# A change to a kernel

A Trainium2 kernel in raw Bass. Each change is traced through the code before it is run; then its result is given, and at the end why.

## The inputs

From the reference program:

~~~python
kernel_name = 'mk_vit_tower_cls_d1_tok_img1024_r4_2eb281'
~~~

The reference program's inputs, by name, type and shape:

~~~text
x: float32 [16, 3, 256, 256]
cls_tok: float32 [1, 1, 256]
L0_attn_in_proj_w: float32 [768, 256]
L0_attn_in_proj_b: float32 [768]
L0_attn_out_w: float32 [256, 256]
L0_attn_out_b: float32 [256]
L0_ffn_w1: float32 [1024, 256]
L0_ffn_conv_w: float32 [1024, 1, 3]
L0_ffn_conv_b: float32 [1024]
L0_ffn_w2: float32 [256, 1024]
~~~

## The kernel

This version passes the check below. Parts that the changes do not touch are left out, as marked.

~~~python
from contextlib import ExitStack
import concourse.bass as bass
from concourse import mybir
ALU = mybir.AluOpType
ACT = mybir.ActivationFunctionType
AX = mybir.AxisListType.X
F32 = mybir.dt.float32
F16 = mybir.dt.float16
BF16 = mybir.dt.bfloat16
I32 = mybir.dt.int32
P = 128
B, CH, H, W = 16, 3, 256, 256
D = 256
S = H + 1
TOPK = 27
SCALE_SLOTS = ((), (), (0, 1), (2, 3), (4, 5, 6), (7,), (8,), (), (9, 10), (11, 12, 13), (14, 15), ())
TAKE_SLOTS = ((), (), (), (0, 1), (2, 3), (4, 5, 6), (7,), (), (8,), (9, 10), (11, 12, 13), (14, 15))
SILU_SLOTS = (6, 9)
TILE_SLOTS = tuple((2 * k, 2 * k + 1) for k in range(8)) + ((),)
TAIL_SILU = (5, 8)
GB = 4
GROUPS = B // GB
BLK = P // GB
ROWS = H // BLK
ROW9 = ROWS + 1
PAIRS = ROWS // 2
PADW = W + 2
SLOTS = 32
HEADS, HD = 16, 16
HEADS_HALF = HEADS // 2
FF = 1024
FT = FF // P
DT = D // P
HI_MASK = -4096
QGRID = 1.5 * 2.0 ** 11
RGRID = 1.5 * 2.0 ** 12
ROUND = 1.5 * 2.0 ** 23
TINY = 1e-36
EPS = 1e-5
C_IDENT, C_IOTA, C_MEAN, C_MEANC, C_ONES = 0, 128, 256, 384, 512
C_MASKH = 640
C_COL = C_MASKH + HEADS_HALF
K_NRGRID, K_TINY, K_ROWBASE, K_KEEP, K_FIRST, K_EPS = range(6)
C_WIDTH = C_COL + 6
# ... lines 45 to 54 left out
    c[:, C_ONES:C_ONES + P] = 1.0
    c[:, C_MASKH:C_MASKH + HEADS_HALF] = p[:, None] // HD == np.arange(HEADS_HALF)[None]
    c[:, C_COL + K_NRGRID] = -RGRID
    c[:, C_COL + K_TINY] = TINY
    c[:, C_COL + K_ROWBASE] = SLOTS * p + SLOTS - 1
    c[:, C_COL + K_KEEP] = p % SLOTS != SLOTS - 1
    c[:, C_COL + K_FIRST] = p % BLK == 0
    c[:, C_COL + K_EPS] = EPS
    return c
class Chain:
    def __init__(self, eng, sem, base=0, lag=0):
        self.eng, self.sem, self.base, self.lag, self.n = eng, sem, base, lag, 0
    def __call__(self, ins):
        self.n += 1
        ins.then_inc(self.sem, 1)
        if self.n > self.lag:
            self.eng.wait_ge(self.sem, self.base + self.n - self.lag)
    def all(self):
        self.eng.wait_ge(self.sem, self.base + self.n)
    def row(self, f):
        if f == 1:
            self.all()
def tower_kernel(nc, x, cls_tok, w_in, b_qk, b_v, w_out, b_out, w1, conv_w, conv_b, w2, const, out):
    U_STEPS = 60
    NORM_STEPS = 50
    G_STEPS = 40
    TILE_STEPS = 30
    QUANT_STEPS = FT
    IMG_IN = 16 * (CH + 2) * GB
    OUT_DONE = 16 * (GB + 1)
    with ExitStack() as ctx:
        def sb(name, shape, dt=F32):
            return ctx.enter_context(nc.sbuf_tensor(name, shape, dt))
        def sem(name):
            return ctx.enter_context(nc.semaphore(name))
        banks = [ctx.enter_context(nc.psum_tensor(f"bank{i}", [P, 512], F32)) for i in range(8)]
        cst = sb("cst", [P, C_WIDTH])
        ident = cst[:, C_IDENT:C_IDENT + P]
        iota = cst[:, C_IOTA:C_IOTA + P]
        ones = cst[:, C_ONES:C_ONES + P]
        mask_h = cst[:, C_MASKH:C_MASKH + HEADS_HALF]
        def col(k, n=P):
            return cst[0:n, C_COL + k:C_COL + k + 1]
        identb = sb("identb", [P, P], BF16)
        img = sb("img", [P, CH, ROWS + 2, PADW])
        h9 = sb("h9", [P, ROW9, D])
        ycls = sb("ycls", [P, 1, D])
        out9 = sb("out9", [P, ROW9, D])
# ... lines 103 to 125 left out
        def arena(name, words):
            mem, used = sb(name, [P, words]), [0]
            def take(n):
                used[0] += n
                assert used[0] <= words, (name, used)
                return mem[:, used[0] - n:used[0]]
            def again():
                used[0] = 0
            return take, again
        take, again = arena("arena1", 18 * CH * W)
        tmp = [[take(CH * W).rearrange("p (c w) -> p c w", c=CH) for _ in range(7)] for _ in range(2)]
# ... lines 137 to 147 left out
        qtokT = take(DT * P).rearrange("p (t n) -> p t n", t=DT)
        qT = take(DT * P).rearrange("p (t n) -> p t n", t=DT)
        onecls = take(P)
        kT = take(2 * DT * S).rearrange("p (f t n) -> p f t n", f=2, t=DT)
        V = take(2 * 2 * D).rearrange("p (f t n) -> p f t n", f=2, t=2)
        qbd = take(DT * HEADS_HALF * SLOTS).rearrange("p (t h q) -> p t h q", t=DT, q=SLOTS)
        attn = take(4 * S).rearrange("p (g n) -> p g n", g=4)
        attnT = take(2 * 2 * 2 * P).rearrange("p (f t n) -> p f t n", f=2, t=2)
        attnT2 = take(2 * 2 * P).rearrange("p (f n) -> p f n", f=2)
        ctxm = take(DT * HEADS_HALF * SLOTS).rearrange("p (t h q) -> p t h q", t=DT, q=SLOTS)
        ctxT = take(DT * P).rearrange("p (t n) -> p t n", t=DT)
        osel = qtokT.rearrange("p t n -> p (t n)")
        sm = take(4 * 4).rearrange("p (k g) -> p k g", k=4)
        again()
        f4 = take(FT * ROW9 * P).rearrange("p (t j b r) -> p t j b r", t=FT, j=ROW9, b=GB)
        def fq_tile(t):
            room = f4[:, t - 1, :, :, :].rearrange("p j b r -> p (j b r)") if t else xT.rearrange("p t b n -> p (t b n)")
            return room[:, 0:ROW9 * P // 2].bitcast(BF16)
        gpad = sb("gpad", [P, 4, S + 2])
        ydw = xT.rearrange("p t b n -> p (t b) n")
        clsT = sb("clsT", [P, DT])
        vcls = sb("vcls", [1, D])
        idle = sb("idle", [P, 48])
        rowB = sb("rowB", [P, GB, S])
        zq = sb("zq", [P, ROW9, D], BF16)
        fmax = zq[:, :, :].rearrange("p r d -> p (r d)").bitcast(F32).rearrange("p (j b r) -> p j b r", j=ROW9, b=GB)
        s2B = fmax
        zT = sb("zT", [P, DT, GB, S], BF16)
        def diagonal(t, k):
            if t < 4:
                room, first = win.rearrange("p t n -> p (t n)"), 0
            elif t < 7:
                room, first = onehotT.rearrange("p r n -> p (r n)"), 4
            else:
                room, first = wout.rearrange("p t n -> p (t n)"), 7
            at = (t - first) * 3 + k
            return room[:, at * P:(at + 1) * P]
        def y_row(j):
            return y8[:, j, :] if j < ROWS else ycls[:, 0, :]
        e_dram = nc.dram_tensor("e_dram", [P, ROWS], F32).ap()
        s_dram = nc.dram_tensor("s_dram", [P, ROWS], F32).ap()
        c_dram = nc.dram_tensor("c_dram", [P, 1], F32).ap()
        ec_dram = nc.dram_tensor("ec_dram", [1, 1], F32).ap()
        table_in = sem("table_in")
        const_in = sem("const_in")
        w1_in, w2_in = sem("w1_in"), sem("w2_in")
        img_in = sem("img_in")
        pads_zero = sem("pads_zero")
        vstep_u = sem("vstep_u"); vstep = sem("vstep"); vstep0 = sem("vstep0")
        maxsq = sem("maxsq"); squares2 = sem("squares2")
        gpad_zero = sem("gpad_zero")
        vnorm = sem("vnorm"); vtiles = sem("vtiles"); vquant = sem("vquant")
        h_saved = sem("h_saved")
        diagonals = sem("diagonals")
        conv_psum = sem("conv_psum"); conv_taken = sem("conv_taken")
        weights_in = sem("weights_in")
        vcls_psum = sem("vcls_psum"); sum2 = sem("sum2"); mean2 = sem("mean2")
        gy_ready = sem("gy_ready"); gx_ready = sem("gx_ready"); mags = sem("mags")
        edge_moved = sem("edge_moved")
        maxima = sem("maxima"); recips = sem("recips")
        quot = sem("quot"); qgrid = sem("qgrid")
        ratio = sem("ratio"); rgrid = sem("rgrid"); hisq = sem("hisq")
        resid = sem("resid"); residsq = sem("residsq")
        arg = sem("arg"); halfrecip = sem("halfrecip")
        root16 = sem("root16"); root16sq = sem("root16sq")
        rstep = sem("rstep"); rstepsq = sem("rstepsq")
        root_in = sem("root_in"); root_seed = sem("root_seed")
        wabs = sem("wabs"); wsum = sem("wsum")
        root2 = sem("root2")
        ctxT_ready = sem("ctxT_ready")
        d_ready = sem("d_ready"); squares = sem("squares")
        y_ready = sem("y_ready"); e_ready = sem("e_ready")
        e_out = sem("e_out"); erow_in = sem("erow_in")
        slots_ready = sem("slots_ready"); slots_out = sem("slots_out"); slot9_in = sem("slot9_in")
        onehot_ready = sem("onehot_ready")
        yT_psum = sem("yT_psum"); yT_taken = sem("yT_taken")
        clsT_psum = sem("clsT_psum"); clsT_taken = sem("clsT_taken")
        qtok_psum = sem("qtok_psum"); qtok_taken = sem("qtok_taken")
        mean_psum = sem("mean_psum")
        q_psum = sem("q_psum"); q_taken = sem("q_taken")
        ohT_psum = sem("ohT_psum"); ohT_taken = sem("ohT_taken")
        k_psum = sem("k_psum"); k_taken = sem("k_taken")
        v_psum = sem("v_psum"); v_taken = sem("v_taken")
        qbd_ready = sem("qbd_ready")
        score_psum = sem("score_psum"); score_max = sem("score_max")
        exps = sem("exps"); attn_ready = sem("attn_ready")
        attnT_psum = sem("attnT_psum"); attnT_taken = sem("attnT_taken")
        ctx_psum = sem("ctx_psum"); ctx_taken = sem("ctx_taken")
        osel_psum = sem("osel_psum"); osel_ready = sem("osel_ready")
        res_psum = sem("res_psum"); res_taken = sem("res_taken")
        zq_ready = sem("zq_ready"); zT_psum = sem("zT_psum"); zT_taken = sem("zT_taken")
        diag_ready = sem("diag_ready"); row_psum = sem("row_psum"); row_taken = sem("row_taken")
        g_psum = sem("g_psum")
# ... lines 241 to 247 left out
        def load_images(queue, g, batches=range(GB)):
            for b in batches:
                lo = b * BLK
                body = x[bass.ds((g * GB + b) * CH, CH), :, :].rearrange("c (p r) w -> p c r w", r=ROWS)
                for c in range(CH):
                    queue.dma_start(img[lo:lo + BLK, c, 1:ROWS + 1, 1:W + 1], body[:, c]).then_inc(img_in, 16)
# ... lines 254 to 259 left out
        def _(sp):
            def load_weights():
                sp.dma_start(win[:, :, :], w_in.rearrange("(t p) n -> p t n", p=P)).then_inc(weights_in, 16)
                sp.dma_start(wout[:, :, :], w_out.rearrange("(t p) n -> p t n", p=P)).then_inc(weights_in, 16)
            sp.dma_start(cst[:, :], const).then_inc(table_in, 16)
            sp.dma_start(h9[:, ROWS, :], cls_tok[0:1, :].to_broadcast([P, D])).then_inc(const_in, 16)
            sp.wait_ge(pads_zero, 1)
            load_images(sp, 0, range(0, GB, 2))
            sp.dma_start(stage.rearrange("p (t n) -> p t n", t=DT),
                         w1.rearrange("(t p) n -> p t n", p=P)).then_inc(w1_in, 16)
            sp.dma_start(stage2.rearrange("p (t n) -> p t n", t=FT),
                         w2.rearrange("(t p) n -> p t n", p=P)).then_inc(w2_in, 16)
            load_weights()
            sp.dma_start(bin_col[:, :], b_qk).then_inc(const_in, 16)
            sp.dma_start(bv_row[:, :], b_v[0:1, :].to_broadcast([P, D])).then_inc(const_in, 16)
            sp.dma_start(bo_row[:, :], b_out[0:1, :].to_broadcast([P, D])).then_inc(const_in, 16)
            sp.dma_start(cw[:, :, :], conv_w).then_inc(const_in, 16)
            sp.dma_start(cb[:, :], conv_b).then_inc(const_in, 16)
            def group(g, first=False, last=False):
                if not last:
                    sp.wait_ge(gx_ready, g * (2 * PAIRS) + 2 * PAIRS)
                    load_images(sp, g + 1)
                if not first:
                    sp.wait_ge(f_ready, g * GB)
                    load_weights()
                if first:
                    sp.wait_ge(e_ready, 1)
                    sp.dma_start(ec_dram, e9[0:1, ROWS:ROW9]).then_inc(e_out, 16)
                    sp.wait_ge(e_out, 16)
                    sp.dma_start(topk[:, 0, 0:1], ec_dram.to_broadcast([GB, 1])).then_inc(erow_in, 16)
                sp.wait_ge(e_ready, g + 1)
                sp.dma_start(e_dram, e9[:, 0:ROWS]).then_inc(e_out, 16)
                sp.wait_ge(e_out, g * 16 + 32)
                sp.dma_start(topk[:, 0, 1:S], e_dram.rearrange("(b r) j -> b (r j)", b=GB)).then_inc(erow_in, 16)
                if not first:
                    store(g - 1)
                sp.wait_ge(slots_ready, g + 1)
                sp.dma_start(s_dram.rearrange("(b r) j -> b (r j)", b=GB), topk[:, 4, 1:S]).then_inc(slots_out, 16)
                if not first:
                    sp.wait_ge(out_done, g * OUT_DONE)
                sp.dma_start(c_dram.rearrange("(b r) o -> b (r o)", b=GB), clsslot[:, :]).then_inc(slots_out, 16)
                sp.wait_ge(slots_out, g * 32 + 32)
                sp.dma_start(slot9[:, 0:ROWS], s_dram).then_inc(slot9_in, 16)
                sp.dma_start(slot9[:, ROWS:ROW9], c_dram).then_inc(slot9_in, 16)
            def store(g):
                sp.wait_ge(out_ready, g + 1)
                for b in range(GB):
                    sp.dma_start(out[bass.ds(g * GB + b, 1), 1:S, :].rearrange("o (p r) d -> (o p) r d", r=ROWS),
                                 out9[b * BLK:(b + 1) * BLK, 0:ROWS, :]).then_inc(out_done, 16)
                sp.dma_start(out[bass.ds(g * GB, GB), 0, :], out9[0:P:BLK, ROWS, :]).then_inc(out_done, 16)
            group(0, first=True)
            with sp.Fori(1, GROUPS - 1) as g:
                group(g)
            group(GROUPS - 1, last=True)
            store(GROUPS - 1)
            sp.wait_ge(out_done, GROUPS * OUT_DONE)
        @block.gpsimd
        def _(pool):
            for edge_col in (0, PADW - 1):
                nc.gpsimd.memset(img[:, :, :, edge_col:edge_col + 1], 0.0)
            for edge_line in (0, ROWS + 1):
                ins = nc.gpsimd.memset(img[:, :, edge_line, 1:W + 1], 0.0)
            ins.then_inc(pads_zero, 1)
        @block.vector
        def _(dve):
            v = nc.vector
            settled = [0]
            def settle():
                settled[0] += 1
                v.memset(idle[:, settled[0]:settled[0] + 1], 0.0)
            def bc(a, n):
                return a.unsqueeze(2).to_broadcast([a.shape[0], a.shape[1], n])
            def hi(out_, in_):
                return v.tensor_scalar(out_.bitcast(I32), in_.bitcast(I32), HI_MASK, None, ALU.bitwise_and)
            def tt(o, a, b, op):
                return v.tensor_tensor(o, a, b, op)
            def stt(o, a, s, b, op0, op1):
                return v.scalar_tensor_tensor(out=o, in0=a, scalar=s, in1=b, op0=op0, op1=op1)
            def ordered_sum(step, rows, src, width, o, ready=None):
                a, b2, c2, d2 = (red[:, 0:rows, k0:k0 + n] for k0, n in ((0, 16), (16, 8), (24, 4), (28, 2)))
                if width == 16:
                    step(v.tensor_reduce(a[:, :, 0:16], src.rearrange("p r (k l) -> p r l k", l=16), AX, ALU.add))
                    f = a.rearrange("p r (m s l) -> p r m s l", m=2, s=2)
                    for m in range(2):
                        step(tt(b2[:, :, 4 * m:4 * m + 4], f[:, :, m, 0, :], f[:, :, m, 1, :], ALU.add))
                    step(tt(c2[:, :, 0:4], b2[:, :, 0:4], b2[:, :, 4:8], ALU.add))
                else:
                    step(v.tensor_reduce(a[:, :, 0:8], src.rearrange("p r (w k) -> p r w k", k=32), AX, ALU.add))
                    step(tt(c2[:, :, 0:4], a[:, :, 0:4], a[:, :, 4:8], ALU.add))
                step(tt(d2[:, :, 0:2], c2[:, :, 0:4:2], c2[:, :, 1:4:2], ALU.add))
                ins = tt(o.unsqueeze(2), d2[:, :, 0:1], d2[:, :, 1:2], ALU.add)
                if ready is None:
                    step(ins)
                else:
                    ins.then_inc(ready, 1)
            def exact_root(step, val, o, n_root, ready=None):
                rows = val.shape[1]
                r, hr, sh, sl, t = (small[:, k, 0:rows] for k in range(8, 13))
                dve.wait_ge(root_seed, n_root)
                step(v.reciprocal(hr, o))
                step(v.tensor_scalar(hr, hr, 0.5, None, ALU.mult))
                step(hi(sh, o))
                step(tt(sl, o, sh, ALU.subtract))
                step(tt(t, sh, sh, ALU.mult))
                step(tt(r, val, t, ALU.subtract))
                step(stt(t, sh, 2.0, sl, ALU.mult, ALU.mult))
                step(tt(r, r, t, ALU.subtract))
                step(tt(t, sl, sl, ALU.mult))
                step(tt(r, r, t, ALU.subtract))
                step(tt(r, r, hr, ALU.mult))
                ins = tt(o, o, r, ALU.add)
                if ready is None:
                    step(ins)
                else:
                    ins.then_inc(ready, 1)
            def rows_of(rows):
                return [a[:, 0:rows, :] for a in ln]
            def norm_mean(step, rows):
                mean = small[:, 0, 0:rows]
                ordered_sum(step, rows, h9[:, 0:rows, :], 16, mean)
                step(v.tensor_scalar(mean, mean, -1.0 / D, None, ALU.mult))
            def norm_variance(step, rows, n_root):
                d, q, qh, ql = rows_of(rows)
                mean, var = small[:, 0, 0:rows], small[:, 1, 0:rows]
                for j in range(rows):
                    v.tensor_scalar(d[:, j, :], h9[:, j, :], mean[:, j:j + 1], None, ALU.add).then_inc(d_ready, 1)
                dve.wait_ge(squares, n_root)
                ordered_sum(step, rows, q, 8, var)
                v.tensor_scalar(var, var, 1.0 / D, EPS, ALU.mult, ALU.add).then_inc(root_in, 1)
            def norm_rows(step, rows, n_root, before_y=None):
                d, q, qh, ql = rows_of(rows)
                mean, var, sd, rsd, sdh, sdl, ssq, nrsd = (small[:, k, 0:rows] for k in range(8))
                def rows_stt(o, a, s, b, op1):
                    for j in range(rows):
                        ins = stt(o[:, j, :], a[:, j, :], s[:, j:j + 1], b[:, j, :], ALU.mult, op1)
                    step(ins)
                exact_root(step, var, sd, n_root)
                step(v.reciprocal(rsd, sd))
                step(v.tensor_scalar(nrsd, rsd, -1.0, None, ALU.mult))
                step(hi(sdh, sd))
                step(tt(sdl, sd, sdh, ALU.subtract))
                for j in range(rows):
                    ins = v.tensor_scalar(q[:, j, :], d[:, j, :], rsd[:, j:j + 1], None, ALU.mult)
# ... lines 403 to 415 left out
                exact_root(step, ssq, e9[:, 0:rows], n_root + 1, e_ready)
            def px(row, w):
                return img[:, :, bass.ds(row, 1), w:w + W].rearrange("p c o w -> p c (o w)")
            def edge_row(o, row):
                return stt(o, px(row, 1), 2.0, px(row, 0), ALU.mult, ALU.add)
            def magnitude_rows(g, i, slot):
                n2 = (g * PAIRS + i) * 2
                u = Chain(dve, vstep_u, (g * PAIRS + i) * U_STEPS, lag=1)
                F = range(2)
                for f in F:
                    u(edge_row(edge[:, 2 + f], 2 * i + f + 2))
                for f in F:
                    gy = tmp[f][1]
                    u(tt(gy, px(2 * i + f, 2), edge[:, 2 + f], ALU.subtract))
                for f in F:
                    gy = tmp[f][1]
                    u(tt(gy, edge[:, f], gy, ALU.add))
                for f in F:
                    gy = tmp[f][1]
                    u.row(f)
                    tt(gy, gy, px(2 * i + f + 2, 2), ALU.subtract).then_inc(gy_ready, 1)
                slot(-2)
                for f in F:
                    u(stt(tmp[f][0], px(2 * i + f + 1, 2), 2.0, px(2 * i + f, 0), ALU.mult, ALU.subtract))
                for f in F:
                    u(stt(tmp[f][2], px(2 * i + f + 1, 0), -2.0, px(2 * i + f, 2), ALU.mult, ALU.add))
                slot(-1)
                for f in F:
                    u(tt(tmp[f][2], tmp[f][2], px(2 * i + f + 2, 0), ALU.subtract))
                for f in F:
                    u(tt(tmp[f][0], tmp[f][0], tmp[f][2], ALU.add))
                for f in F:
                    u.row(f)
                    tt(tmp[f][0], tmp[f][0], px(2 * i + f + 2, 2), ALU.add).then_inc(gx_ready, 1)
                slot(0)
                for f in F:
                    a, b, mx = tmp[f][0:3]
                    dve.wait_ge(mags, n2 + f + 1)
                    tt(mx, a, b, ALU.max).then_inc(maxima, 1)
                for f in F:
                    a, b, mx, mn = tmp[f][0:4]
                    u(tt(mn, a, b, ALU.min))
                for f in F:
                    mx, mn, mh = tmp[f][2:5]
                    dve.wait_ge(maxima, n2 + f + 1)
                    u(hi(mh, mx))
                for f in F:
                    mx, mn, mh, ml = tmp[f][2:6]
                    u(tt(ml, mx, mh, ALU.subtract))
                slot(1)
                for f in F:
                    a, b, mx, mn, mh, ml, t = tmp[f]
                    dve.wait_ge(recips, n2 + f + 1)
                    u(tt(b, mx, t, ALU.mult))
                for f in F:
                    a, b, mx, mn, mh, ml, t = tmp[f]
                    u(stt(a, b, -2.0, t, ALU.add, ALU.mult))
                for f in F:
                    a, b, mx, mn, mh, ml, t = tmp[f]
                    u.row(f)
                    tt(b, mn, a, ALU.mult).then_inc(quot, 1)
                slot(2)
                for f in F:
                    a, b, mx, mn, mh, ml, t = tmp[f]
                    dve.wait_ge(qgrid, n2 + f + 1)
                    u(stt(t, b, -QGRID, mh, ALU.add, ALU.mult))
                for f in F:
                    a, b, mx, mn, mh, ml, t = tmp[f]
                    u(tt(t, mn, t, ALU.subtract))
                for f in F:
                    a, b, mx, mn, mh, ml, t = tmp[f]
                    u(stt(ml, b, -QGRID, ml, ALU.add, ALU.mult))
                for f in F:
                    a, b, mx, mn, mh, ml, t = tmp[f]
                    u(tt(t, t, ml, ALU.subtract))
                for f in F:
                    a, b, mx, mn, mh, ml, t = tmp[f]
                    u(tt(t, t, a, ALU.mult))
                for f in F:
                    a, b, mx, mn, mh, ml, t = tmp[f]
                    u.row(f)
                    stt(b, b, -QGRID, t, ALU.add, ALU.subtract).then_inc(ratio, 1)
                slot(3)
                for f in F:
                    a, b, mx, uu = tmp[f][0:4]
                    dve.wait_ge(rgrid, n2 + f + 1)
                    stt(a, uu, -RGRID, b, ALU.add, ALU.subtract).then_inc(resid, 1)
                for f in F:
                    a, b, mx, uu, hsq, lsq, t = tmp[f]
                    dve.wait_ge(resid, n2 + f + 1)
                    u(stt(t, uu, -RGRID, a, ALU.add, ALU.mult))
                slot(4)
                for f in F:
                    a, b, mx, uu, hsq, lsq, t = tmp[f]
                    dve.wait_ge(residsq, n2 + f + 1)
                    u(stt(t, t, -2.0, lsq, ALU.mult, ALU.add))
                for f in F:
                    a, b, mx, uu, hsq, lsq, t = tmp[f]
                    u.row(f)
                    stt(b, hsq, 1.0, t, ALU.add, ALU.add).then_inc(arg, 1)
                slot(5)
                for f in F:
                    rsq, b, mx, y0 = tmp[f][0:4]
                    dve.wait_ge(halfrecip, n2 + f + 1)
                    stt(sh16[:, f], b, 2.0, y0, ALU.mult, ALU.mult).then_inc(root16, 1)
                slot(6)
                for f in F:
                    rsq, b = tmp[f][0:2]
                    dve.wait_ge(root16sq, n2 + f + 1)
                    u(tt(rsq, b, rsq, ALU.subtract))
                for f in F:
                    rsq, b, mx, y0, x1 = tmp[f][0:5]
                    u(tt(x1, rsq, y0, ALU.mult))
                for f in F:
                    x1, s1 = tmp[f][4:6]
                    u(tt(s1, sh16[:, f], x1, ALU.add))
                for f in F:
                    s1, xp = tmp[f][5:7]
                    u.row(f)
                    tt(xp, s1, sh16[:, f], ALU.subtract).then_inc(rstep, 1)
                for f in F:
                    x1, s1, xp = tmp[f][4:7]
                    dve.wait_ge(rstep, n2 + f + 1)
                    u(stt(x1, sh16[:, f], 2.0, xp, ALU.mult, ALU.mult))
                for f in F:
                    rsq, x1 = tmp[f][0], tmp[f][4]
                    u(tt(rsq, rsq, x1, ALU.subtract))
                slot(7)
                for f in F:
                    rsq, xsq = tmp[f][0:2]
                    dve.wait_ge(rstepsq, n2 + f + 1)
                    u(tt(rsq, rsq, xsq, ALU.subtract))
                for f in F:
                    rsq, b, mx, y0 = tmp[f][0:4]
                    u(tt(rsq, rsq, y0, ALU.mult))
                for f in F:
                    rsq, s1 = tmp[f][0], tmp[f][5]
                    u(tt(rsq, s1, rsq, ALU.add))
                for f in F:
                    rsq, b, mx = tmp[f][0:3]
                    u(tt(rsq, mx, rsq, ALU.mult))
                slot(8)
                for f in F:
                    rsq, t = tmp[f][0], tmp[f][6]
                    u(tt(t[:, 0, :], rsq[:, 0, :], rsq[:, 1, :], ALU.add))
                for f in F:
                    rsq, t = tmp[f][0], tmp[f][6]
                    u(tt(h9[:, bass.ds(2 * i + f, 1), :].rearrange("p o w -> p (o w)"), t[:, 0, :], rsq[:, 2, :], ALU.add))
                u.all()
                dve.wait_ge(edge_moved, n2 + 2)
                settle()
                assert u.n == U_STEPS, u.n
            def ffn_tiles(w, gf, j, k):
                if k == 0:
                    dve.wait_ge(row_taken, gf * 3 + 3)
                conv, scale = TILE_SLOTS[k - 1] if k > 0 else (), TILE_SLOTS[k]
                nt = (gf * GB + 2 * j) * FT
                for tap in (0, 2):
                    for i in conv:
                        t = i % FT
                        yd, gp = (ydw, ydw_odd)[i // FT][:, t, :], gpad[:, i % 4, tap:tap + S]
                        if tap == 0:
                            dve.wait_ge(mid_ready, 2 * j * FT + i + 1)
                            w(stt(yd, gp, cw[:, t, tap:tap + 1], yd, ALU.mult, ALU.add))
                            if len(conv) == 1:
                                w.all()
                        else:
                            if t == FT - 1:
                                w.all()
                            ins = stt(yd, gp, cw[:, t, tap:tap + 1], yd, ALU.mult, ALU.add)
                            if t == FT - 1:
# ... lines 587 to 589 left out
                for i in scale:
# ... lines 591 to 593 left out
                    tt(gpad[:, i % 4, 1:S + 1], (A0, A1, B0, B1)[i % 4][:, 0:S],
                       rowB[:, bass.ds(2 * j + i // FT, 1), :].rearrange("p o n -> p (o n)"), ALU.mult).then_inc(gd_ready, 1)
            def ffn_scale(gf, j, k):
                if k == 0:
                    dve.wait_ge(row_taken, gf * 3 + 3)
                nt = (gf * GB + 2 * j) * FT
                for i in SCALE_SLOTS[k + 2]:
                    if i >= 4:
                        dve.wait_ge(conv_psum, nt + i - 3)
                    dve.wait_ge(g_psum, nt + i + 1)
                    tt(gpad[:, i % 4, 1:S + 1], (A0, A1, B0, B1)[i % 4][:, 0:S],
                       rowB[:, bass.ds(2 * j + i // FT, 1), :].rearrange("p o n -> p (o n)"), ALU.mult).then_inc(gd_ready, 1)
            def hidden_maxima(gf, b):
                dve.wait_ge(f_ready, gf * GB + b + 1)
                return v.tensor_reduce(fmax[:, :, bass.ds(b, 1), :].rearrange("p j o r -> p j (o r)"),
                                       f4[:, :, :, bass.ds(b, 1), :].rearrange("p t j o r -> p j (o r) t"), AX, ALU.max,
                                       apply_absolute_value=True)
            def ffn_quantize(step, gf, batches, meanwhile_1, meanwhile_2):
                am, sc, dq = small2[:, 0, :], small2[:, 1, :], small2[:, 2, :]
                for b in batches:
                    ins = hidden_maxima(gf, b)
                ins.then_inc(fmax_ready, 1)
                meanwhile_1()
                for k in range(3):
                    dve.wait_ge(fmaxT_psum, gf * 3 + k + 1)
                    bank = (T0, T1, C0)[k]
                    nr = (4, 4, 1)[k]
                    v.tensor_reduce(am[:, 4 * k:4 * k + nr], bank[:, 0:nr * P].rearrange("p (r n) -> p r n", n=P),
                                    AX, ALU.max).then_inc(fmaxT_taken, 1)
                dve.wait_ge(fmaxT_taken, gf * 3 + 3)
                step(v.tensor_scalar(am, am, 1e-5, None, ALU.max))
                step(v.reciprocal(sc, am))
                step(v.tensor_scalar(sc, sc, 127.0, None, ALU.mult))
                step(v.tensor_scalar(dq, am, alpha[:, 1:2], None, ALU.mult))
                tt(onehot[:, :, :], ident.unsqueeze(1).to_broadcast([P, ROW9, P]), bc(sc, P), ALU.mult).then_inc(diag2_ready, 1)
                meanwhile_2()
                dve.wait_ge(row2_taken, gf * 3 + 3)
                u = Chain(dve, vquant, gf * QUANT_STEPS, lag=1)
                f3 = f4.rearrange("p t j b r -> p t (j b r)")
                for t in range(FT + 1):
                    if t < FT:
                        u(tt(f3[:, t, :], f3[:, t, :], s2B.rearrange("p j b r -> p (j b r)"), ALU.mult))
                    else:
                        u.all()
                    if t > 0:
                        if t > 1:
                            dve.wait_ge(fq_ready, gf * FT + t - 1)
                        v.tensor_scalar(fq_tile(t - 1), f3[:, t - 1, :], ROUND, ROUND,
                                        ALU.add, ALU.subtract).then_inc(fq_ready, 1)
                assert u.n == QUANT_STEPS, u.n
            def ffn_result(step, gf):
                dq = small2[:, 2, :]
                for k in range(5):
                    dve.wait_ge(o_psum, gf * 5 + k + 1)
                    r0, r1 = 2 * k, min(2 * k + 2, ROW9)
                    for r in range(r0, r1):
                        ins = stt(out9[:, r, :], (A0, A1, C0, C1, B0)[k][:, (r - r0) * D:(r - r0 + 1) * D],
                                  dq[:, r:r + 1], out9[:, r, :], ALU.mult, ALU.add)
                    ins.then_inc(o_taken, 1)
                dve.wait_ge(o_taken, gf * 5 + 5)
                v.memset(small[:, 15, 0:1], 0.0).then_inc(out_ready, 1)
                dve.wait_ge(out_ready, gf + 1)
                settle()
# ... lines 657 to 685 left out
            def selected_tokens(step, g):
                dve.wait_ge(qtok_psum, g + 1)
                v.tensor_copy(qtokT, C0[:, 0:DT * P].rearrange("p (t n) -> p t n", t=DT)).then_inc(qtok_taken, 1)
            def values(step, g, b):
                dve.wait_ge(v_psum, g * GB + b + 1)
                tt(V[:, b % 2], B0[:, :].rearrange("p (t n) -> p t n", t=2),
                   bv_row[:, :].unsqueeze(1).to_broadcast([P, 2, D]), ALU.add).then_inc(v_taken, 1)
            def queries(step, g, b):
                if b == 0:
                    dve.wait_ge(q_taken, g * 2 + 2)
                else:
                    dve.wait_ge(score_psum, (g * GB + b) * 4)
                for t in range(DT):
                    ins = tt(qbd[:, t, :, :],
                             qT[:, t, b * SLOTS:(b + 1) * SLOTS].unsqueeze(1).to_broadcast([P, HEADS_HALF, SLOTS]),
                             bc(mask_h, SLOTS), ALU.mult)
                ins.then_inc(qbd_ready, 1)
# ... lines 703 to 709 left out
            def attention_weights(step, g, b):
                nb = g * GB + b
                dve.wait_ge(exps, nb * 4 + 4)
                step(v.reciprocal(sm[:, 3, :], sm[:, 2, :]))
                for hg in range(4):
                    v.tensor_scalar(attn[:, hg, :], attn[:, hg, :], sm[:, 3, hg:hg + 1], None, ALU.mult).then_inc(attn_ready, 1)
# ... lines 716 to 725 left out
            def attend(step, g):
                dve.wait_ge(osel_psum, g + 1)
                step(stt(osel, A0[:, 0:D], col(K_KEEP), bo_row[:, :], ALU.mult, ALU.add))
                dve.wait_ge(mean_psum, g + 1)
                stt(osel, A1[:, 0:D], 1.0 / S, osel, ALU.mult, ALU.add).then_inc(osel_ready, 1)
                for k in range(5):
                    dve.wait_ge(res_psum, g * 5 + k + 1)
                    r0, r1 = 2 * k, min(2 * k + 2, ROW9)
                    tt(out9[:, r0:r1, :], (A1, B0, B1, C0, C1)[k][:, 0:(r1 - r0) * D].rearrange("p (r n) -> p r n", n=D),
                       out9[:, r0:r1, :], ALU.add).then_inc(res_taken, 1)
                z = ln[0]
                total, nmean, sq, rms, rstd, am, sc, dq = (token[:, k, :] for k in range(8))
                dve.wait_ge(sum2, g + 1)
                v.tensor_scalar(nmean, total, -1.0 / D, None, ALU.mult).then_inc(mean2, 1)
                dve.wait_ge(mean2, g + 1)
                for row in range(ROW9):
                    ins = v.tensor_scalar(z[:, row, :], out9[:, row, :], nmean[:, row:row + 1], None, ALU.add)
                step(ins)
                step(v.tensor_reduce(am, z, AX, ALU.max, apply_absolute_value=True))
                dve.wait_ge(root2, g + 1)
                step(v.reciprocal(rstd, rms))
                step(tt(am, am, rstd, ALU.mult))
                step(v.tensor_scalar(am, am, 1e-5, None, ALU.max))
                step(v.reciprocal(sc, am))
                step(stt(sc, sc, 127.0, rstd, ALU.mult, ALU.mult))
                step(v.tensor_scalar(dq, am, alpha[:, 0:1], None, ALU.mult))
                for row in range(ROW9):
                    ins = v.tensor_scalar(z[:, row, :], z[:, row, :], sc[:, row:row + 1], ROUND, ALU.mult, ALU.add)
                step(ins)
                v.tensor_scalar(zq[:, :, :], z, ROUND, None, ALU.subtract).then_inc(zq_ready, 1)
                tt(diag[:, :, :], ident.unsqueeze(1).to_broadcast([P, ROW9, P]), bc(dq, P), ALU.mult).then_inc(diag_ready, 1)
                dve.wait_ge(zq_ready, g + 1)
            def norm_tokens(step, g, rows, before_y=None):
                norm_rows(step, rows, g * 2 + 1, before_y)
                dve.wait_ge(e_ready, g + 1)
            def first_rows(step, g):
                dve.wait_ge(img_in, g * IMG_IN + IMG_IN)
                for f in range(2):
                    step(edge_row(edge[:, f], f))
                settle()
            def slots_0(step, g):
                def slot(k):
                    if k == -2:
                        select(step, g)
                    if k == -1:
                        values(step, g, 0)
                        slots_to_onehots(step, g)
                    if k == 0: selected_tokens(step, g)
                    if k == 1: queries(step, g, 0)
                    if k == 2: score_maxima(step, g, 0)
                    if k == 3:
                        attention_weights(step, g, 0)
                        values(step, g, 1)
                        queries(step, g, 1)
                    if k == 6: context(step, g, 0)
                    if k == 7: score_maxima(step, g, 1)
                    if k == 8:
                        attention_weights(step, g, 1)
                        values(step, g, 2)
                        queries(step, g, 2)
                        dve.wait_ge(h_saved, g + 1)
                return slot
            def slots_1(step, g):
                def slot(k):
                    if k == -1: context(step, g, 1)
                    if k == 1: score_maxima(step, g, 2)
                    if k == 2:
                        attention_weights(step, g, 2)
                        values(step, g, 3)
                        queries(step, g, 3)
                    if k == 4: context(step, g, 2)
                    if k == 5: score_maxima(step, g, 3)
                    if k == 7: attention_weights(step, g, 3)
                    if k == 8: context(step, g, 3)
                return slot
            norm_step = Chain(dve, vnorm)
            first_rows(norm_step, 0)
            with dve.Fori(0, PAIRS) as i:
                magnitude_rows(0, i, lambda k: None)
            step = Chain(dve, vstep0)
            dve.wait_ge(table_in, 16)
            dve.wait_ge(const_in, 16 * 6)
            step(v.tensor_copy(identb[:, :], ident))
            step(v.tensor_scalar(bo_row[:, :], bo_row[:, :], col(K_KEEP), None, ALU.mult))
            step(v.memset(ones_row, 1.0))
            for k, (raw, width, dst) in enumerate(((stage, FF, w1q), (stage2, D, w2q))):
                dve.wait_ge((w1_in, w2_in)[k], 16)
                v.tensor_reduce(alpha[:, k:k + 1], raw, AX, ALU.add, apply_absolute_value=True).then_inc(wabs, 1)
            for k, (raw, dst) in enumerate(((stage, w1q), (stage2, w2q))):
                a = alpha[:, k:k + 1]
                dve.wait_ge(wsum, k + 1)
                step(v.tensor_scalar(a, (C0, C1)[k][:, 0:1], 1.0 / (FF * D), 1e-5, ALU.mult, ALU.max))
                step(v.reciprocal(small[:, 0, 0:1], a))
                step(v.tensor_scalar(raw, raw, small[:, 0, 0:1], ROUND, ALU.mult, ALU.add))
                step(v.tensor_scalar(raw, raw, ROUND, -1.0, ALU.subtract, ALU.max))
                step(v.tensor_scalar(dst.rearrange("p t n -> p (t n)"), raw, 1.0, None, ALU.min))
            step(v.tensor_scalar(alpha[:, :], alpha[:, :], 1.0 / 127.0, None, ALU.mult))
            v.memset(gpad[:, :, :], 0.0).then_inc(gpad_zero, 1)
            dve.wait_ge(gpad_zero, 1)
            norm_mean(norm_step, ROW9)
            norm_variance(norm_step, ROW9, 1)
            norm_tokens(norm_step, 0, ROW9)
            dve.wait_ge(vcls_psum, 1)
            norm_step(tt(vcls[:, :], C0[0:1, 0:D], bv_row[0:1, :], ALU.add))
            settle()
            assert norm_step.n == NORM_STEPS + 1, norm_step.n
            with dve.Fori(1, GROUPS) as g:
                gl = g - 1
                norm_step = Chain(dve, vnorm, g * NORM_STEPS + 1)
                step = Chain(dve, vstep, gl * G_STEPS)
                first_rows(norm_step, g)
                magnitude_rows(g, 0, slots_0(step, gl))
                magnitude_rows(g, 1, slots_1(step, gl))
                attend(step, gl)
                settle()
                with dve.Fori(0, 2) as j:
                    magnitude_rows(g, 2 + j, lambda k: ffn_scale(gl, j, k))
                ffn_quantize(step, gl, range(GB), lambda: norm_mean(norm_step, ROWS),
                             lambda: norm_variance(norm_step, ROWS, g * 2 + 1))
                norm_tokens(norm_step, g, ROWS, lambda: dve.wait_ge(o_psum, gl * 5 + 5))
                ffn_result(step, gl)
                assert (norm_step.n, step.n) == (NORM_STEPS, G_STEPS), (norm_step.n, step.n)
            gl = GROUPS - 1
            step = Chain(dve, vstep, gl * G_STEPS)
            values(step, gl, 0)
            select(step, gl)
            slots_to_onehots(step, gl)
            selected_tokens(step, gl)
            queries(step, gl, 0)
            for b in range(GB):
                score_maxima(step, gl, b)
                if b < GB - 1:
                    values(step, gl, b + 1)
                    queries(step, gl, b + 1)
                attention_weights(step, gl, b)
                context(step, gl, b)
            dve.wait_ge(h_saved, gl + 1)
            attend(step, gl)
            settle()
            with dve.Fori(0, 2) as j:
                w = Chain(dve, vtiles, j * TILE_STEPS, lag=1)
# ... lines 867 to 870 left out
                settle()
            ffn_quantize(step, gl, range(1, GB, 2), lambda: None, lambda: None)
            ffn_result(step, gl)
        @block.scalar
        def _(act):
# ... lines 876 to 888 left out
            def magnitude_rows(g, i, slot):
                n2 = (g * PAIRS + i) * 2
                F = range(2)
                for f in F:
                    b = tmp[f][1]
                    act.wait_ge(gy_ready, n2 + f + 1)
                    s.activation(b, b, ACT.Abs)
                for f in F:
# ... lines 897 to 899 left out
                for f in F:
                    a = tmp[f][0]
                    act.wait_ge(gx_ready, n2 + f + 1)
                    s.activation(a, a, ACT.Abs).then_inc(mags, 1)
                slot(0)
                for f in F:
                    mx, t = tmp[f][2], tmp[f][6]
                    act.wait_ge(maxima, n2 + f + 1)
                    s.activation(t, mx, ACT.Square).then_inc(maxsq, 1)
                for f in F:
                    t = tmp[f][6]
                    act.wait_ge(maxsq, n2 + f + 1)
                    s.activation(t, t, ACT.Abs_reciprocal_sqrt, bias=col(K_TINY)).then_inc(recips, 1)
                slot(1)
                for f in F:
                    b = tmp[f][1]
                    act.wait_ge(quot, n2 + f + 1)
                    s.activation(b, b, ACT.Copy, bias=QGRID, scale=-1.0).then_inc(qgrid, 1)
                slot(2)
                for f in F:
                    b, uu = tmp[f][1], tmp[f][3]
                    act.wait_ge(ratio, n2 + f + 1)
                    s.activation(uu, b, ACT.Copy, bias=RGRID).then_inc(rgrid, 1)
                for f in F:
                    uu, hsq = tmp[f][3:5]
                    act.wait_ge(rgrid, n2 + f + 1)
                    s.activation(hsq, uu, ACT.Square, bias=col(K_NRGRID)).then_inc(hisq, 1)
                for f in F:
                    a, lsq = tmp[f][0], tmp[f][5]
                    act.wait_ge(resid, n2 + f + 1)
                    s.activation(lsq, a, ACT.Square).then_inc(residsq, 1)
                slot(3)
                slot(4)
                for f in F:
                    b, y0 = tmp[f][1], tmp[f][3]
                    act.wait_ge(arg, n2 + f + 1)
                    s.activation(y0, b, ACT.Abs_reciprocal_sqrt, scale=4.0).then_inc(halfrecip, 1)
                slot(5)
                for f in F:
                    rsq = tmp[f][0]
                    act.wait_ge(root16, n2 + f + 1)
                    s.activation(rsq, sh16[:, f], ACT.Square).then_inc(root16sq, 1)
                slot(6)
                for f in F:
                    xsq, xp = tmp[f][1], tmp[f][6]
                    act.wait_ge(rstep, n2 + f + 1)
                    s.activation(xsq, xp, ACT.Square).then_inc(rstepsq, 1)
                slot(7)
                slot(8)
                slot(9)
            def silu(gf, b, half, yd=ydw):
                fb = f4[:, :, :, bass.ds(b, 1), :].rearrange("p t j o r -> p t j (o r)")
                s.activation(fb[:, :, 0:ROWS, :], yd[:, :, 1:S].rearrange("p t (r j) -> p t j r", j=ROWS), ACT.Silu)
                s.activation(fb[:, :, ROWS, :], yd[:, :, 0:1].to_broadcast([P, FT, BLK]), ACT.Silu).then_inc(f_ready, 1)
# ... lines 954 to 1001 left out
            def queries(g):
                for t in range(DT):
                    act.wait_ge(q_psum, g + 1)
                    s.activation(qT[:, t, :], C1[:, t * P:(t + 1) * P], ACT.Identity,
                                 bias=bin_col[:, t:t + 1]).then_inc(q_taken, 1)
                for k in range(3):
                    nr = (4, 4, 1)[k]
                    act.wait_ge(ohT_psum, g * 3 + k + 1)
                    s.activation(onehotT[:, 4 * k:4 * k + nr, :],
                                 (T0, T1, B1)[k][:, 0:nr * P].rearrange("p (r n) -> p r n", n=P),
                                 ACT.Copy).then_inc(ohT_taken, 1)
# ... lines 1013 to 1030 left out
            def save_tokens(g):
                act.wait_ge(slot9_in, g * 32 + 32)
                s.activation(out9[:, :, :], h9[:, :, :], ACT.Copy).then_inc(h_saved, 1)
            def attend(g):
                total, nmean, sq, rms = (token[:, k, :] for k in range(4))
                for k in range(5):
                    act.wait_ge(res_taken, g * 5 + k + 1)
                    for row in range(2 * k, min(2 * k + 2, ROW9)):
                        ins = s.activation(ln[1][:, row, :], out9[:, row, :], ACT.Copy, accum_out=total[:, row:row + 1])
                ins.then_inc(sum2, 1)
                act.wait_ge(mean2, g + 1)
                for row in range(ROW9):
                    ins = s.activation(ln[2][:, row, :], out9[:, row, :], ACT.Square, bias=nmean[:, row:row + 1],
                                       accum_out=sq[:, row:row + 1])
                ins.then_inc(squares2, 1)
                act.wait_ge(squares2, g + 1)
# ... lines 1047 to 1068 left out
            def slots_0(g):
                def slot(k):
                    if k == -2: keys(g, 0)
                    if k == 0: queries(g)
                    if k == 2: exponentials(g, 0)
                    if k == 3: keys(g, 1)
                    if k == 4: weights_transposed(g, 0)
                    if k == 6: save_tokens(g)
                    if k == 7: exponentials(g, 1)
                    if k == 8:
                        weights_transposed(g, 1)
                        keys(g, 2)
                return slot
            def slots_1(g):
                def slot(k):
                    if k == 1: exponentials(g, 2)
                    if k == 2: weights_transposed(g, 2)
                    if k == 3: keys(g, 3)
                    if k == 6: exponentials(g, 3)
                    if k == 8: weights_transposed(g, 3)
                return slot
# ... lines 1090 to 1092 left out
            with act.Fori(0, PAIRS) as i:
                magnitude_rows(0, i, lambda k: None)
            act.wait_ge(const_in, 16 * 6)
            norm_squares(lambda j: ln[0][:, j, :], d_ready, 0, ROW9)
            norm_roots(0, ROW9)
            for t in range(DT):
                act.wait_ge(clsT_psum, t + 1)
                s.activation(clsT[:, t:t + 1], (A0, A1)[t][:, 0:1], ACT.Copy).then_inc(clsT_taken, 1)
            tokens_transposed(0)
            with act.Fori(1, GROUPS) as g:
                gl = g - 1
                magnitude_rows(g, 0, slots_0(gl))
# ... lines 1105 to 1107 left out
                with act.Fori(0, 2) as j:
                    magnitude_rows(g, 2 + j, lambda k: ffn_take(gl, j, k))
                norm_squares(lambda j: ln[0][:, j, :], d_ready, g, ROWS)
                ffn_scales(gl)
                norm_roots(g, ROWS)
                tokens_transposed(g)
            gl = GROUPS - 1
            keys(gl, 0)
            queries(gl)
# ... lines 1117 to 1129 left out
        def _(pe):
# ... lines 1131 to 1308 left out
            transposed(0)
            with pe.Fori(1, GROUPS) as g:
                attention(g - 1)
                feed_forward(g - 1, convolve=True)
                transposed(g, g * 5)
            attention(GROUPS - 1)
            feed_forward(GROUPS - 1, convolve=False)
def build(nc, arrays):
    def inp(name, shape):
        return nc.dram_tensor(name, shape, F32, kind="ExternalInput").ap()
    args = [inp(n, a.shape) for n, a in arrays.items()]
    out = nc.dram_tensor("out", (B, S, D), F32, kind="ExternalOutput").ap()
    tower_kernel(nc, *args, out)
# ... lines 1322 to 1326 left out
    def lay(a, shape=None, t=False):
        a = np.asarray(a)
        a = a.T if t else a.reshape(shape)
        return np.ascontiguousarray(a)
# ... lines 1331 to 1349 left out
~~~

## The check

Each version is built for the chip and then run in the instruction-level simulator with its race detector on. The run must end, and the outputs must be finite and agree with the reference within bounds. A version can fail by a data race, a semaphore race, a deadlock, NaN or inf, wrong values, a read of memory that it has not written, or a refusal by the build. The simulator fills memory that was never written with NaN and refuses most reads of bytes that still belong to an earlier tile.

## Change 1, to the kernel above

~~~diff
--- before.py
+++ after.py
@@ -75,7 +75,7 @@
         if f == 1:
             self.all()
 def tower_kernel(nc, x, cls_tok, w_in, b_qk, b_v, w_out, b_out, w1, conv_w, conv_b, w2, const, out):
-    U_STEPS = 60
+    U_STEPS = 54
     NORM_STEPS = 50
     G_STEPS = 40
     TILE_STEPS = 30
@@ -168,6 +168,7 @@
         clsT = sb("clsT", [P, DT])
         vcls = sb("vcls", [1, D])
         idle = sb("idle", [P, 48])
+        poolmark = sb("poolmark", [P, 2])
         rowB = sb("rowB", [P, GB, S])
         zq = sb("zq", [P, ROW9, D], BF16)
         fmax = zq[:, :, :].rearrange("p r d -> p (r d)").bitcast(F32).rearrange("p (j b r) -> p j b r", j=ROW9, b=GB)
@@ -214,6 +215,7 @@
         root_in = sem("root_in"); root_seed = sem("root_seed")
         wabs = sem("wabs"); wsum = sem("wsum")
         root2 = sem("root2")
+        hypots = sem("hypots"); row_sums = sem("row_sums"); half_sums = sem("half_sums")
         ctxT_ready = sem("ctxT_ready")
         d_ready = sem("d_ready"); squares = sem("squares")
         y_ready = sem("y_ready"); e_ready = sem("e_ready")
@@ -320,6 +322,19 @@
             for edge_line in (0, ROWS + 1):
                 ins = nc.gpsimd.memset(img[:, :, edge_line, 1:W + 1], 0.0)
             ins.then_inc(pads_zero, 1)
+            for f in range(2):
+                nc.gpsimd.memset(poolmark[:, f:f + 1], 0.0).then_inc(row_sums, 1)
+            n = 0
+            for g in range(GROUPS):
+                if g > 0:
+                    pool.wait_ge(h_saved, g)
+                for row in range(ROWS):
+                    hyp = tmp[row % 2][0]
+                    n += 1
+                    pool.wait_ge(hypots, n)
+                    nc.gpsimd.tensor_tensor(hyp[:, 0, :], hyp[:, 0, :], hyp[:, 1, :], ALU.add).then_inc(half_sums, 1)
+                    pool.wait_ge(half_sums, n)
+                    nc.gpsimd.tensor_tensor(h9[:, row, :], hyp[:, 0, :], hyp[:, 2, :], ALU.add).then_inc(row_sums, 1)
         @block.vector
         def _(dve):
             v = nc.vector
@@ -374,8 +389,9 @@
                     ins.then_inc(ready, 1)
             def rows_of(rows):
                 return [a[:, 0:rows, :] for a in ln]
-            def norm_mean(step, rows):
+            def norm_mean(step, rows, g):
                 mean = small[:, 0, 0:rows]
+                dve.wait_ge(row_sums, g * ROWS + ROWS + 2)
                 ordered_sum(step, rows, h9[:, 0:rows, :], 16, mean)
                 step(v.tensor_scalar(mean, mean, -1.0 / D, None, ALU.mult))
             def norm_variance(step, rows, n_root):
@@ -436,6 +452,7 @@
                     tt(gy, gy, px(2 * i + f + 2, 2), ALU.subtract).then_inc(gy_ready, 1)
                 slot(-2)
                 for f in F:
+                    dve.wait_ge(row_sums, n2 + f + 1)
                     u(stt(tmp[f][0], px(2 * i + f + 1, 2), 2.0, px(2 * i + f, 0), ALU.mult, ALU.subtract))
                 for f in F:
                     u(stt(tmp[f][2], px(2 * i + f + 1, 0), -2.0, px(2 * i + f, 2), ALU.mult, ALU.add))
@@ -553,14 +570,9 @@
                     u(tt(rsq, s1, rsq, ALU.add))
                 for f in F:
                     rsq, b, mx = tmp[f][0:3]
-                    u(tt(rsq, mx, rsq, ALU.mult))
+                    u.row(f)
+                    tt(rsq, mx, rsq, ALU.mult).then_inc(hypots, 1)
                 slot(8)
-                for f in F:
-                    rsq, t = tmp[f][0], tmp[f][6]
-                    u(tt(t[:, 0, :], rsq[:, 0, :], rsq[:, 1, :], ALU.add))
-                for f in F:
-                    rsq, t = tmp[f][0], tmp[f][6]
-                    u(tt(h9[:, bass.ds(2 * i + f, 1), :].rearrange("p o w -> p (o w)"), t[:, 0, :], rsq[:, 2, :], ALU.add))
                 u.all()
                 dve.wait_ge(edge_moved, n2 + 2)
                 settle()
@@ -783,7 +795,6 @@
                         attention_weights(step, g, 1)
                         values(step, g, 2)
                         queries(step, g, 2)
-                        dve.wait_ge(h_saved, g + 1)
                 return slot
             def slots_1(step, g):
                 def slot(k):
@@ -822,7 +833,7 @@
             step(v.tensor_scalar(alpha[:, :], alpha[:, :], 1.0 / 127.0, None, ALU.mult))
             v.memset(gpad[:, :, :], 0.0).then_inc(gpad_zero, 1)
             dve.wait_ge(gpad_zero, 1)
-            norm_mean(norm_step, ROW9)
+            norm_mean(norm_step, ROW9, 0)
             norm_variance(norm_step, ROW9, 1)
             norm_tokens(norm_step, 0, ROW9)
             dve.wait_ge(vcls_psum, 1)
@@ -836,11 +847,12 @@
                 first_rows(norm_step, g)
                 magnitude_rows(g, 0, slots_0(step, gl))
                 magnitude_rows(g, 1, slots_1(step, gl))
+                dve.wait_ge(row_sums, g * ROWS + 6)
                 attend(step, gl)
                 settle()
                 with dve.Fori(0, 2) as j:
                     magnitude_rows(g, 2 + j, lambda k: ffn_scale(gl, j, k))
-                ffn_quantize(step, gl, range(GB), lambda: norm_mean(norm_step, ROWS),
+                ffn_quantize(step, gl, range(GB), lambda: norm_mean(norm_step, ROWS, g),
                              lambda: norm_variance(norm_step, ROWS, g * 2 + 1))
                 norm_tokens(norm_step, g, ROWS, lambda: dve.wait_ge(o_psum, gl * 5 + 5))
                 ffn_result(step, gl)
~~~

### Trace

1. The diff, hunk by hunk.
 - `U_STEPS` goes from 60 to 54 (base of semaphore `vstep_u`).
 - A new SBUF tensor `poolmark` [P, 2] F32.
 - New semaphores `hypots`, `row_sums`, `half_sums`.
 - GpSimd, after `pads_zero`: two memsets that raise `row_sums`, then 32 unrolled row bodies that read and write `tmp[row % 2][0]` and write `h9[:, row, :]`.
 - `norm_mean` takes `g` and waits on `row_sums`.
 - `magnitude_rows`: a `row_sums` wait before the first write of `tmp[f][0]`; the product now raises `hypots`; four VectorE adds go.
 - `slots_0` loses `dve.wait_ge(h_saved, g + 1)`.
 - Both `norm_mean` callers pass a group, and `dve.wait_ge(row_sums, g * ROWS + 6)` comes before `attend`.

2. Step count. Six `u(...)` calls go per pair: the product twice, the channel-0/1 sum twice, the `h9` sum twice. 60 − 6 = 54, so `assert u.n == U_STEPS` and the base `(g * PAIRS + i) * U_STEPS` agree. `u.row(f)` adds nothing to `u.n`.

3. Do the product's inputs stand complete? For f=0 the product reads `rsq` from `u(tt(rsq, s1, rsq, ALU.add))`. With lag 1, the wait after the f=1 add demands n − 1, which covers the f=0 add. For f=1, `u.row(1)` calls `all()`. Both reads are ordered by a semaphore; the Trainium skill says that the DRAIN after each VectorE op does not make a same-engine read-after-write safe.

4. Values of `row_sums`. The memsets give 2. After R rows in total it is 2 + R. Pair i of group g has `n2 = (g*PAIRS+i)*2` and waits for `n2 + f + 1`.
 - g=0, i=0: 1 and 2, met by the memsets.
 - g=0, i=1: 3 and 4, meaning rows 0 and 1 are summed.
 - g=2, i=0: n2=16, so 17 and 18; 2+15 and 2+16 mean rows 14 and 15 of the global count are done.
 - g=3, i=3: n2=30, so 31 and 32, rows 28 and 29 done.
 Each wait is for the previous user of the same `tmp[f][0]`. The final value is 34.

5. GpSimd side. `n` runs 1..32; VectorE raises `hypots` in f order 0, 1 per pair, so n=1 is `tmp[0][0]`, n=2 is `tmp[1][0]`, and n=32 is `tmp[1][0]`: `row % 2` equals f. The in-place add raises `half_sums`, and `pool.wait_ge(half_sums, n)` precedes the second add, which reads it. Each of the three semaphores has one incrementing engine and is never cleared. Every wait names one point in that engine's sequence, so no different increment can satisfy it out of turn.

6. Is the operand legal? `nc.gpsimd.tensor_tensor` has F32 SBUF operands [P, 256] only, with no PSUM. The argument order is that of `v.tensor_tensor(o, a, b, op)`. The addition remains (ch0 + ch1) + ch2 in fp32, as in the removed code; the skill's GPSIMD page says the ordinary elementwise path computes in fp32. Values therefore hold.

7. The product is no longer counted in `u`; does anything overwrite `mx` = `tmp[f][2]` while it is still read? `u.all()` at the pair's end no longer covers the product. The next pair first writes `tmp[f][1]` and `edge`, which the product does not touch. The write to `tmp[f][2]` comes after both `row_sums` waits, and row f's sum follows its `hypots`. The overwrite is held back.

8. Other users of `tmp`. Nothing printed reads the old partial in `tmp[f][6]` later. ScalarE's `Abs` on `tmp[f][0]` waits for `gx_ready`, raised after VectorE has passed the `row_sums` wait. `ln` is declared in left-out lines and may share the first arena. Even so, `attend` starts after `g * ROWS + 6` = 2 + 8g + 4, all four rows of pairs 0 and 1. ScalarE's `ln[1]` write in it follows `res_taken`, after that wait. Between pair 3 and `norm_mean`, the only printed VectorE work is `hidden_maxima`, from `f4` into `fmax`, that is `zq`. Then `g * ROWS + ROWS + 2` demands all eight rows (10 for g=0, 34 for g=3). In the prologue the `stage`, `w1q`, `alpha` and `gpad` work comes before that wait. `stage` is loaded by SP with no wait on any magnitude work, so it could not sit in `tmp` even before the change.

9. `h9` write after read. Group g's rows 0..7 are written after `pool.wait_ge(h_saved, g)`. `save_tokens(g-1)` raises `h_saved` to g on the copy that reads `h9`. VectorE's earlier `h9` reads in `norm_mean` and `norm_variance` precede `e_ready`, then SP, `slots_ready`, `slot9_in`, and ScalarE's `h_saved`; that chain reaches GpSimd. Row `ROWS` (the class token) is not written by GpSimd.

10. `h9` read after write. `norm_mean` waits for all rows, and `norm_variance` follows on VectorE. `save_tokens` waits for `slot9_in`, which descends from the same VectorE work. PE's printed lines show no `h9` operand; its attention code is left out.

11. The removed `h_saved` wait also ordered `out9`: ScalarE writes it in `save_tokens`, VectorE adds into it in `attend`. Is that order lost? GpSimd passes `h_saved >= g` before any row of group g, and VectorE waits for `row_sums >= 8g+6`, which needs four of those rows. With gl = g − 1, `h_saved >= gl + 1` holds transitively. The tail keeps its own `dve.wait_ge(h_saved, gl + 1)`.

12. Deadlock. Group 1, pair 0: VectorE needs `row_sums` 9 and 10, all of group 0, already awaited in the prologue's `norm_mean`. It runs to `hypots` 9 and 10. GpSimd needs `h_saved` 1, raised at ScalarE's `slot(6)`, which precedes the `rstepsq` activations VectorE needs anyway. `slot9_in` depends on SP after `slots_ready`; `select` and `slots_to_onehots` are partly left out but sit at slots −2 and −1, earlier than any GpSimd dependency. Pair 1 then needs `row_sums` 11 and 12, which GpSimd can supply. GpSimd waits on nothing later than that. The first pair of group 0 depends only on the unconditional memsets.

13. Neighbours and loops. The new GpSimd memsets touch separate columns of `poolmark`, never read. The skill warns that consecutive Pool instructions are no barrier between cores, but each core here reads its own partitions and `half_sums` is waited on besides. The VectorE port sharing costs time only. The `g` used in waits inside `Fori` is the loop's own value. The growth is 8 bytes per partition and three semaphores; the SBUF total cannot be formed from the printed lines.

14. Weighing. No access was found without an order, and every counter agrees on first, middle and last trips. The riskiest new access is GpSimd reading and writing `tmp[f][0]` while VectorE moves on; `dve.wait_ge(row_sums, n2 + f + 1)` closes it, with `g * ROWS + 6` doing so for `attend` and for `out9`. The residual doubt lies in left-out aliases. The forecast is that the version passes.

Verdict before the run: it passes the check (chance of passing: 88 in 100).

### Result

The version passed the check. It also gave the right result on a Trainium2 chip.

## Why change 1 passed

A near version failed with a data race:

~~~text
RaceCondition: Single-core race (core 0)
WRITE(arena1) without proper synchronization with prior op READ(arena1) which is Pool instruction #33, but this WRITE is only synchronized with Pool instructions through #31.
Prior Instruction I-386 :  PL TensorTensor wait:S[half_sums]>=11 out=[dt.float32@h9_set+512:[[2304, 128], [1, 256]]] in=[dt.float32@arena1_set:[[13824, 128], [1, 256]], dt.float32@arena1_set+512:[[13824, 128], [1, 256]]] op=AluOpType.add  update:S[row_sums]++1
[cut]
~~~

From that version to this one:

~~~diff
--- before.py
+++ after.py
@@ -848,4 +848,5 @@
                 magnitude_rows(g, 0, slots_0(step, gl))
                 magnitude_rows(g, 1, slots_1(step, gl))
+                dve.wait_ge(row_sums, g * ROWS + 6)
                 attend(step, gl)
                 settle()
~~~

The place most easily broken is the handover of `tmp[f][0]` from GpSimd's row sums to whatever next reuses those bytes of `arena1`. Inside the pairs, `dve.wait_ge(row_sums, n2 + f + 1)` covers it, but only for the previous pair's rows. In group 1, pair 1 has `n2` = 10 and waits for 11 and 12, so with the two memsets counted it covers rows up to n = 10. The sums of n = 11 and 12 (rows 2 and 3) remain open when `attend` starts.

The added `dve.wait_ge(row_sums, g * ROWS + 6)` asks for 14 = 2 + 12 and closes both. The near version lacks only this line. Its message names the sum with `wait:S[half_sums]>=11`, writing `h9_set+512` (row 2), still reading `arena1` at offset 0, where `tmp[0][0]` is the first take. The conflicting write counts as synchronized only through #31, two Pool instructions before #33, which fits the sum of n = 10.

The message does not print the writer. Likely it is VectorE's write of `z = ln[0]` in `attend`, but the placement of `ln` is left out.

The rule comes from the code and the message: a reuse of those bytes must wait for the count of the last GpSimd read. Before the change VectorE did these adds itself and `u.all()` covered them.

The trace in hindsight. Step 8 decided it: `attend` starts only after "2 + 8g + 4", all four rows of pairs 0 and 1, and the trace saw that `ln` may share the first arena. Step 14 named that wait beside the in-pair one. One clause of step 12 is false: `slots_to_onehots` sits at slot −1, which comes after `dve.wait_ge(row_sums, n2 + f + 1)`, so it is not "earlier than any GpSimd dependency". In pair 0 that wait is already met by the previous group's `norm_mean`, so the step's conclusion of no deadlock stands. Steps 8 and 10 rested partly on left-out lines (where `ln` lies, PE's use of `h9`), and step 12 on `select` and `slots_to_onehots`. The near run shows that a write to `arena1` does meet an open row sum without this line; the simulator pass settles the other left-out aliases for the simulator, and the chip run gave the right result.

To carry over. When the last reads of a scratch buffer move to another engine, check every later reuse of those bytes, including the code after the loop body, for a wait on that engine's final count; a wait at the top of the next trip does not cover code that runs before it.
